# A change to a kernel

A Trainium2 kernel in raw Bass. Each change is traced through the code before it is run; then its result is given, and at the end why.

## The inputs

The reference program's inputs, by name, type and shape:

~~~text
x: float32 [4096, 128]
adj: float32 [4096, 4096]
L0_gnn_W1: float32 [64, 128]
L0_gnn_W2: float32 [64, 64]
L0_gnn_W3: float32 [64, 128]
L0_gnn_U1: float32 [2, 128, 128]
L0_gnn_U2: float32 [2, 128, 128]
L0_gnn_ln_g: float32 [128]
L0_gnn_ln_b: float32 [128]
~~~

## The kernel

This version passes the check below. Parts that the changes do not touch are left out, as marked.

~~~python
import math
from contextlib import ExitStack
import concourse.bass as bass
from concourse import mybir
FP32 = mybir.dt.float32
FP32R = mybir.dt.float32r
BF16 = mybir.dt.bfloat16
INT32 = mybir.dt.int32
ALU = mybir.AluOpType
ACT = mybir.ActivationFunctionType
AX = mybir.AxisListType
def gnn_kernel(
    nc: bass.Bass,
    x: bass.AP,
    xT: bass.AP,
    adj: bass.AP,
    adjT: bass.AP,
    w1: bass.AP,
    w2T: bass.AP,
    w3T: bass.AP,
    u1T: bass.AP,
    u2T: bass.AP,
# ... lines 23 to 25 left out
):
    N, D = x.shape
    DA = w1.shape[0]
    STEPS = u1T.shape[1]
    P = 128
    T = N // P
    BI = adjT.shape[3]
    NB = N // BI
    TB = BI // P
    JT = N // P
    UNIT = 1024
    NU = N // UNIT
    UB = TB * NU
    MU = JT // 2
    CHUNK = 256
    CU = UNIT // CHUNK
    NC8 = NU * CU * 8
    TOP = 64
    ROUNDS = TOP // 8
    SORTS = 2 * ROUNDS
    NS = SORTS // (NU * CU)
    JQ = JT // 4
    assert JT == 2 * UB
    TOP_P = 0.9
    LN_EPS = 1e-5
    SPAN = 10.75
    assert (1 - TOP_P) / N > 2.0 ** -15.5
    FIRST = 10
    FINE = 23
    FLOOR = -20.0
    NONE = 1 << 20
    LOWEST = -1e30
    ctx = ExitStack()
    with ctx:
        def sb(name, shape, dt=FP32):
            return ctx.enter_context(nc.sbuf_tensor(name, shape, dt))
        def pb(name, shape, dt=FP32):
            return ctx.enter_context(nc.psum_tensor(name, shape, dt))
        def sem(name):
            return ctx.enter_context(nc.semaphore(name))
        xa_dram = nc.dram_tensor("xa_dram", [N, D], FP32, kind="Internal").ap()
        list_dram = [nc.dram_tensor(f"list_dram{s}", [N + P, 2], INT32, kind="Internal").ap() for s in range(STEPS)]
        cut_dram = [nc.dram_tensor(f"cut_dram{s}", [N, 1], FP32, kind="Internal").ap() for s in range(STEPS)]
        norm_dram = [nc.dram_tensor(f"norm_dram{s}", [P * T, 1], FP32, kind="Internal").ap() for s in range(STEPS)]
# ... lines 70 to 76 left out
        qA = sb("qA", [P, BI], FP32R)
        qB = sb("qB", [DA + 2, BI], FP32R)
        adj_in = sb("adj_in", [P, 2, JQ, BI])
        nat_in = sb("nat_in", [P, 2, UNIT])
# ... lines 81 to 97 left out
        before = sb("before", [P, P])
# ... lines 99 to 110 left out
        umax = sb("umax", [P, T * NU])
# ... lines 112 to 160 left out
        power = sb("power", [P, TB])
        rowexp = adj_in[:].rearrange("p h a b -> p h (a b)")
        rest = ebuf[:, 0:N // UNIT, :].rearrange("p a b -> p (a b)")
        psL = [pb(f"psL{b}", [P, UNIT]) for b in range(3)]
        psO = pb("psO", [P, BI])
        psT = pb("psT", [P, TB, D])
        psQ = psT[:].rearrange("p t d -> p (t d)")
        psS = psQ
        loaded = sem("loaded")
        ready = sem("ready")
        pool_c = sem("pool_c")
        met = sem("met")
        w_ps, w_sb, z_sb = sem("w_ps"), sem("w_sb"), sem("z_sb")
        chain_v = sem("chain_v")
        sorted_v = sem("sorted_v")
        chain_a = sem("chain_a")
        wiped = sem("wiped")
        stored = sem("stored")
        def step_sems(s):
            names = ["k_ps", "k_act", "k_dve"]
            for phase in ("r", "m"):
                names += [f"{phase}_{name}" for name in (
                    "q_ps", "q_hi", "q_lo",
                    "l_ps", "exp_done",
                    "o_sb", "n_ps", "y_sb",
                    "yt_ps", "yt_sb", "z_ps", "z_add")]
            names += ["umax", "adj_used", "nat_used"]
            names += ["st_rel", "st_prob", "st_half", "st_ehalf", "st_hard", "st_before", "st_place"]
            names += ["listed", "cut_out", "counted"]
            names += ["h_gid", "h_x", "h_ref", "h_xt", "h_xts", "h_q", "h_qhi", "h_qlo", "h_l", "h_exp",
                      "h_flag", "h_flags", "h_mid", "h_log", "h_cut", "h_norm", "h_out", "h_done"]
            names += ["norm_in", "cut_in", "cut_used", "masked", "mixed", "xa_out", "var_sb", "rstd_sb", "res_sb"]
            signals = {name: sem(f"{name}{s}") for name in names}
            for name in ("adj_in", "nat_in"):
                signals[name] = [sem(f"{name}{s}_{k}") for k in range(2)]
            return signals
        S = [step_sems(s) for s in range(STEPS)]
        block = ctx.enter_context(nc.Block())
        LOADS = 10
        def cols(i, w=BI):
            return bass.ds(i * w, w)
        def buffer(k, units):
            return 1 if k == units - 1 and units % 3 == 1 else k % 3
        def user_before(k, units):
            before = [b for b in range(-units, k) if buffer(b % units, units) == buffer(k, units)]
            return before[-1]
        def slot(k, units):
            return k * units // 16
        def features(s):
            return xn if s == 0 else xa
        def flows(s):
            return xn if s == 0 else xf
        @block.sync
        def _(sp):
            for dst, src in ((xn[:], x.rearrange("(t p) d -> p t d", p=P)), (xaT[:], xT), (w1_sb[:], w1),
                             (w2T_sb[:], w2T), (wk[:, 0:DA], w3T), (wk[:, DA:P], w3T), (u_sb[:, 0], u1T),
                             (u_sb[:, 1], u2T), (gain[:], ln_g), (shift[:], ln_b)):
                sp.dma_start(dst, src).then_inc(loaded, 16)
            sp.wait_ge(ready, 1)
            for s in range(STEPS):
                sp.dma_start(list_dram[s].rearrange("(p t) c -> p (t c)", p=P), fresh[:]).then_inc(wiped, 16)
            for s in range(STEPS):
                g = S[s]
                def rank_loads(i, first):
                    for r in range(4):
                        if not (first and r < 2):
                            sp.wait_ge(g["adj_used"], i * 4 + r - 1)
                        sp.dma_start(adj_in[:, r % 2], adjT[i, :, r * JQ:(r + 1) * JQ, :]).then_inc(g["adj_in"][r % 2], 16)
                rank_loads(0, True)
                with sp.Fori(1, NB) as i:
                    rank_loads(i, False)
                sp.wait_ge(g["h_done"], 1)
                sp.dma_start(norm[:], norm_dram[s].rearrange("(p t) o -> p (t o)", p=P)).then_inc(g["norm_in"], 16)
                def mix_loads(i, first):
                    if not first:
                        sp.wait_ge(g["cut_used"], i)
                    rows = cut_dram[s].rearrange("n o -> o n")[:, bass.ds(i * BI, BI)]
                    sp.dma_start(cutA[DA:DA + 1, :], rows).then_inc(g["cut_in"], 16)
                    sp.dma_start(cutA[DA + 1:DA + 2, :], rows).then_inc(g["cut_in"], 16)
                    sp.dma_start(cutB[DA + 1:DA + 2, :], rows).then_inc(g["cut_in"], 16)
                def mix_store(i):
                    if s < STEPS - 1:
                        sp.wait_ge(g["m_y_sb"], i + 1)
                        sp.dma_start(xa_dram[bass.ds(i * BI, BI), :].rearrange("(t p) d -> p t d", p=P),
                                     xa[:, bass.ds(i * TB, TB), :]).then_inc(g["xa_out"], 16)
                    else:
                        sp.wait_ge(g["res_sb"], i + 1)
                        sp.dma_start(out[bass.ds(i * BI, BI), :].rearrange("(t p) d -> p t d", p=P),
                                     t1[:]).then_inc(stored, 16)
# ... lines 250 to 258 left out
        def _(pool):
            n = 0
            def link(ins):
                nonlocal n
                n += 1
                ins.then_inc(pool_c, 1)
                pool.wait_ge(pool_c, n)
# ... lines 266 to 281 left out
            for s in range(STEPS):
                g = S[s]
                source = x if s == 0 else xa_dram
                if s == 0:
                    pool.wait_ge(wiped, 16 * STEPS)
                for i in range(NB):
                    pool.wait_ge(g["st_place"], i + 1)
                    rows = slice(i * TB, (i + 1) * TB)
                    with nc.allow_non_contiguous_dma(reason="cuts go out in row order"):
# ... lines 291 to 300 left out
                if s > 0:
                    pool.wait_ge(S[s - 1]["xa_out"], 16 * NB)
                pool.wait_ge(g["cut_out"], 32 * NB)
                pool.wait_ge(g["counted"], 1)
                tiles = pool.value_load(count[0:1, 0:1], min_val=1, max_val=T)
                def gather(n):
                    pool.dma_start(gid[:], list_dram[s][bass.ds(n * P, P), :]).then_inc(g["h_gid"], 16)
                    pool.wait_ge(g["h_gid"], n * 16 + 16)
                    pool.sem_inc(met, 1)
                    for dst, src in ((xg, source), (href, cut_dram[s])):
                        nc.gpsimd.indirect_dma_start(
                            out=dst[:], out_offset=None, in_=src,
                            in_offset=bass.IndirectOffsetOnAxis(ap=gid[:, 0:1], axis=0),
                            bounds_check=N - 1, oob_is_err=False).then_inc(g["h_x"], 16)
# ... lines 315 to 336 left out
                if s == STEPS - 1:
                    with pool.Fori(0, NB) as i:
                        for ln in range(2):
                            pool.wait_ge(g["var_sb"], i * 2 + ln + 1)
                            nc.gpsimd.tensor_tensor(rstd[:], var[:], power[:], ALU.pow).then_inc(g["rstd_sb"], 1)
        @block.tensor
        def _(pe):
            pe.wait_ge(loaded, 16 * LOADS)
            nc.tensor.matmul(psQ[:, 0:DA], w1_sb[:], w2T_sb[:], start=True, stop=True).then_inc(w_ps, 1)
            pe.wait_ge(w_sb, 1)
            pe.wait_ge(ready, 2)
            for s in range(STEPS):
                g = S[s]
                xs, fs = features(s), flows(s)
                if s > 0:
                    pe.wait_ge(S[s - 1]["m_z_add"], NB)
                nc.tensor.matmul(psQ, wk[:], xaT[:, 0:BI], start=True, stop=True).then_inc(g["k_ps"], 1)
                with pe.Fori(1, NB) as i:
                    pe.wait_ge(g["k_dve"], i)
                    nc.tensor.matmul(psQ, wk[:], xaT[:, cols(i)], start=True, stop=True).then_inc(g["k_ps"], 1)
                pe.wait_ge(g["k_dve"], NB)
                def finish_transpose(ph, i):
                    pe.wait_ge(g[f"{ph}_o_sb"], i + 1)
                    for t in range(TB):
                        last = nc.tensor.transpose(psT[:, t, :], oT[:, t * P:(t + 1) * P], ident[:])
                    last.then_inc(g[f"{ph}_n_ps"], 1)
                def finish_back(ph, i):
                    pe.wait_ge(g[f"{ph}_y_sb"], i + 1)
                    for t in range(TB):
                        last = nc.tensor.transpose(psT[:, t, :], yn[:, t, :], ident[:])
                    last.then_inc(g[f"{ph}_yt_ps"], 1)
                def finish_u(ph, i):
                    pe.wait_ge(g[f"{ph}_yt_sb"], i + 1)
                    for t in range(TB):
                        last = nc.tensor.matmul(psT[:, t, :], yT[:, t * P:(t + 1) * P],
                                                u_sb[:, 0 if ph == "r" else 1, s, :], start=True, stop=True)
                    last.then_inc(g[f"{ph}_z_ps"], 1)
                def rank_q(i):
                    nc.tensor.matmul(psQ, wq[:], xaT[:, cols(i)], start=True, stop=True).then_inc(g["r_q_ps"], 1)
                def rank_block(i, prev, more):
                    def adj_part(j):
                        r = j // JQ
                        if j % JQ == 0:
                            pe.wait_ge(g["adj_in"][r % 2], (i * 2 + r // 2) * 16 + 16)
                        last = nc.tensor.matmul(psO[:], fs[:, j, :], adj_in[:, r % 2, j % JQ, :],
                                                start=(j == 0), stop=(j == JT - 1))
                        if j % JQ == JQ - 1:
                            last.then_inc(g["adj_used"], 1)
                    pe.wait_ge(g["r_q_lo"], i + 1)
                    for t in range(TB):
                        for u in range(NU):
                            k = t * NU + u
                            if not (prev is None and user_before(k, UB) < 0):
                                pe.wait_ge(g["r_exp_done"], i * UB + user_before(k, UB) + 1)
                            for hb in range(2):
                                c = (u * 2 + hb) * BI
                                o = psL[buffer(k, UB)][:, hb * BI:(hb + 1) * BI]
                                nc.tensor.matmul(o, qA[:, t * P:(t + 1) * P], kA[:, c:c + BI], start=True, stop=False)
                                last = nc.tensor.matmul(o, qB[0:DA, t * P:(t + 1) * P], kB[0:DA, c:c + BI],
                                                        start=False, stop=True)
                            last.then_inc(g["r_l_ps"], 1)
                            if k == 1:
                                if prev is not None:
                                    pe.wait_ge(g["r_o_sb"], i)
                                adj_part(0)
                                adj_part(1)
                            if k > 0:
                                adj_part(2 * k)
                                adj_part(2 * k + 1)
                            if k == UB - 1 and more:
                                if prev is not None:
                                    pe.wait_ge(g["st_place"], prev + 1)
                                rank_q(i + 1)
                            if prev is not None:
                                if k == slot(2, UB):
                                    finish_transpose("r", prev)
                                if k == slot(7, UB):
                                    finish_back("r", prev)
                                if k == slot(10, UB):
                                    finish_u("r", prev)
                                if k == slot(14, UB):
                                    pe.wait_ge(g["r_z_add"], prev + 1)
                                    ranks(prev)
                def ranks(i):
                    pe.wait_ge(g["st_hard"], i + 1)
                    nc.tensor.matmul(psS[:, 0:TB], before[:], hard[:], start=True, stop=True)
                    nc.tensor.matmul(psS[:, TB:2 * TB], ones[:], hard[:], start=True, stop=True).then_inc(g["st_before"], 1)
                rank_q(0)
                rank_block(0, None, True)
                with pe.Fori(1, NB - 1) as i:
                    rank_block(i, i - 1, True)
                rank_block(NB - 1, NB - 2, False)
                pe.wait_ge(g["st_place"], NB - 1)
                finish_transpose("r", NB - 1)
                finish_back("r", NB - 1)
                finish_u("r", NB - 1)
                pe.wait_ge(g["r_z_add"], NB)
                ranks(NB - 1)
                pe.wait_ge(g["counted"], 1)
                tiles = pe.value_load(count[0:1, 0:1], min_val=1, max_val=T)
                def prepare(n):
                    pe.wait_ge(g["h_x"], n * 32 + 32)
                    nc.tensor.transpose(psT[:, 0, :], xg[:], ident[:]).then_inc(g["h_xt"], 1)
                    pe.wait_ge(g["h_xts"], n + 1)
                    nc.tensor.matmul(psQ[:, 0:P], wq[:], oT[:, 0:P], start=True, stop=True).then_inc(g["h_q"], 1)
                    pe.wait_ge(g["h_qlo"], n + 1)
                    for u in range(NU):
                        if u >= 3:
                            pe.wait_ge(g["h_exp"], n * NU + u - 2)
                        for hb in range(2):
                            cc = (u * 2 + hb) * BI
                            o = psL[u % 3][:, hb * BI:(hb + 1) * BI]
                            nc.tensor.matmul(o, qA[:, 0:P], kA[:, cc:cc + BI], start=True, stop=False)
                            last = nc.tensor.matmul(o, qB[0:DA, 0:P], kB[0:DA, cc:cc + BI], start=False, stop=True)
                        last.then_inc(g["h_l"], 1)
                    pe.wait_ge(g["h_exp"], n * NU + NU)
                prepare(0)
# ... lines 454 to 458 left out
                def mix_q(i):
                    nc.tensor.matmul(psQ, wq[:], xaT[:, cols(i)], start=True, stop=True).then_inc(g["m_q_ps"], 1)
                def mix_block(i, prev, more):
                    def logits(u):
                        if not (prev is None and u < 2):
                            pe.wait_ge(g["m_exp_done"], i * MU + u - 1)
                        for hb in range(2):
                            j = 2 * u + hb
                            o = psL[u % 2][:, hb * BI:(hb + 1) * BI]
                            nc.tensor.matmul(o, kA[:, j * P:(j + 1) * P], qA[:], start=True, stop=False)
                            last = nc.tensor.matmul(o, kB[:, j * P:(j + 1) * P], qB[:], start=False, stop=True)
                        last.then_inc(g["m_l_ps"], 1)
                    def weigh(u):
                        pe.wait_ge(g["masked"], i * MU + u + 1)
                        if u == 0 and prev is not None:
                            pe.wait_ge(g["m_o_sb"], i)
                        for hb in range(2):
                            j = 2 * u + hb
                            last = nc.tensor.matmul(psO[:], xs[:, j, :], ekept[:, u % 2, hb * BI:(hb + 1) * BI],
                                                    start=(j == 0), stop=(j == JT - 1))
                        last.then_inc(g["mixed"], 1)
                    pe.wait_ge(g["m_q_lo"], i + 1)
                    LAG = 2
                    for u in range(MU):
                        logits(u)
                        if u >= LAG:
                            weigh(u - LAG)
                        if prev is not None:
                            if u == slot(3, MU):
                                finish_transpose("m", prev)
                            if u == slot(6, MU):
                                finish_back("m", prev)
                            if u == slot(9, MU):
                                finish_u("m", prev)
                            if u == slot(14, MU):
                                pe.wait_ge(g["m_z_add"], prev + 1)
                    if more:
                        mix_q(i + 1)
                    for u in range(MU - LAG, MU):
                        weigh(u)
                mix_q(0)
                mix_block(0, None, True)
                with pe.Fori(1, NB - 1) as i:
                    mix_block(i, i - 1, True)
                mix_block(NB - 1, NB - 2, False)
                finish_transpose("m", NB - 1)
                finish_back("m", NB - 1)
                finish_u("m", NB - 1)
        @block.scalar
        def _(act):
            act.wait_ge(w_ps, 1)
            nc.scalar.copy(wq[:, 0:DA], psQ[:, 0:DA])
            nc.scalar.copy(wq[:, DA:P], psQ[:, 0:DA]).then_inc(w_sb, 1)
            for s in range(STEPS):
                g = S[s]
                with act.Fori(0, NB) as i:
                    act.wait_ge(g["k_ps"], i + 1)
                    nc.scalar.copy(kA[:, cols(i)], psQ)
                    nc.scalar.copy(kB[0:DA, cols(i)], psQ[0:DA, :]).then_inc(g["k_act"], 1)
                def q_hi(ps, sb_, i):
                    act.wait_ge(ps, i + 1)
                    nc.scalar.copy(qA[:], psQ).then_inc(sb_, 1)
                def o_copy(ph, i):
                    if ph == "r":
                        act.wait_ge(g["adj_used"], i * 4 + 4)
                    else:
                        act.wait_ge(g["mixed"], i * MU + MU)
                    nc.scalar.copy(oT[:], psO[:]).then_inc(g[f"{ph}_o_sb"], 1)
                def y_copy(ph, i):
                    act.wait_ge(g[f"{ph}_yt_ps"], i + 1)
                    src = psT[:, :, :].rearrange("p t d -> p (t d)")
                    if ph == "m" and s < STEPS - 1:
                        nc.scalar.copy(xaT[:, cols(i)], src)
                    nc.scalar.copy(yT[:], src).then_inc(g[f"{ph}_yt_sb"], 1)
                def stats_prob(i):
                    act.wait_ge(g["st_rel"], i + 1)
                    nc.scalar.activation(ue[:], ud[:], ACT.Exp)
                    nc.scalar.activation(prob[:], rel[:], ACT.Exp).then_inc(g["st_prob"], 1)
                def stats_half(i):
                    act.wait_ge(g["st_half"], i + 1)
                    nc.scalar.activation(ehalf[:], half[:], ACT.Exp).then_inc(g["st_ehalf"], 1)
                def nat_load(i, k):
                    rows = adj[bass.ds(i * BI + (k // NU) * P, P), (k % NU) * UNIT:(k % NU + 1) * UNIT]
                    act.dma_start(nat_in[:, k % 2], rows).then_inc(g["nat_in"][k % 2], 16)
                def rank_block(i, prev, more):
                    for t in range(TB):
                        for u in range(NU):
                            k = t * NU + u
                            act.wait_ge(g["umax"], i * UB + k + 1)
                            ps = psL[buffer(k, UB)]
                            nc.scalar.activation(ps[:], ps[:], ACT.Exp, bias=umax[:, bass.ds(i * UB + k, 1)],
                                                 scale=1.0, accum_out=usum[:, bass.ds(i * UB + k, 1)]).then_inc(g["r_exp_done"], 1)
                            if s == 0:
                                act.wait_ge(g["nat_in"][k % 2], (i * (UB // 2) + k // 2) * 16 + 16)
                                nc.scalar.activation(nat_in[:, k % 2, :], nat_in[:, k % 2, :], ACT.Copy,
                                                     accum_out=rsum[:, bass.ds(i * UB + k, 1)]).then_inc(g["nat_used"], 1)
                                if k < UB - 2 or more:
                                    act.wait_ge(g["nat_used"], i * UB + k + 1)
                                    nat_load(i + (k + 2) // UB, (k + 2) % UB)
                            if k == UB - 3 and more:
                                q_hi(g["r_q_ps"], g["r_q_hi"], i + 1)
                            if k == UB - 2:
                                o_copy("r", i)
                            if prev is not None:
                                if k == slot(4, UB):
                                    stats_prob(prev)
                                if k == slot(8, UB):
                                    y_copy("r", prev)
                                if k == slot(12, UB):
                                    stats_half(prev)
                if s == 0:
                    nat_load(0, 0)
                    nat_load(0, 1)
                q_hi(g["r_q_ps"], g["r_q_hi"], 0)
                rank_block(0, None, True)
                with act.Fori(1, NB - 1) as i:
                    rank_block(i, i - 1, True)
                rank_block(NB - 1, NB - 2, False)
                stats_prob(NB - 1)
                y_copy("r", NB - 1)
                stats_half(NB - 1)
                act.wait_ge(g["counted"], 1)
                tiles = act.value_load(count[0:1, 0:1], min_val=1, max_val=T)
                def prepare(n):
                    act.wait_ge(g["h_xt"], n + 1)
                    nc.scalar.copy(oT[:, 0:P], psT[:, 0, :]).then_inc(g["h_xts"], 1)
                    act.wait_ge(g["h_q"], n + 1)
                    nc.scalar.copy(qA[:, 0:P], psQ[:, 0:P]).then_inc(g["h_qhi"], 1)
                    act.wait_ge(g["h_x"], n * 32 + 32)
                    turn = n % 2
                    for u in range(NU):
                        act.wait_ge(g["h_l"], n * NU + u + 1)
                        nc.scalar.activation(rowexp[:, bass.ds(turn, 1), u * UNIT:(u + 1) * UNIT].rearrange("p o a -> p (o a)"),
                                             psL[u % 3][:], ACT.Exp, bias=href[:], scale=1.0,
                                             accum_out=hsum[:, bass.ds(turn, 1), u]).then_inc(g["h_exp"], 1)
                prepare(0)
                with act.Fori(0, tiles) as c:
                    prepare(c + 1)
                    act.wait_ge(g["h_mid"], c + 1)
                    act.wait_ge(g["h_ref"], c + 1)
                    nc.scalar.activation(hlog[:], hmid[:], ACT.Ln).then_inc(g["h_log"], 1)
                    act.wait_ge(g["h_log"], c + 1)
                    nc.scalar.activation(hcut[:], hlog[:], ACT.Identity, bias=href_out[:], scale=-1.0).then_inc(g["h_cut"], 1)
                def mix_block(i, prev, more):
                    for u in range(MU):
                        act.wait_ge(g["m_l_ps"], i * MU + u + 1)
                        if not (prev is None and u < 2):
                            act.wait_ge(g["masked"], i * MU + u - 1)
                        nc.scalar.activation(eraw[:, u % 2, :], psL[u % 2][:], ACT.Exp).then_inc(g["m_exp_done"], 1)
                        if prev is not None and u == slot(7, MU):
                            y_copy("m", prev)
                    if more:
                        q_hi(g["m_q_ps"], g["m_q_hi"], i + 1)
                    o_copy("m", i)
# ... lines 613 to 619 left out
        def _(dve):
            linked = [0]
            sorting = [0]
            def fresh_chain():
                dve.sem_clear(chain_v)
                linked[0] = 0
            def link(ins):
                linked[0] += 1
                ins.then_inc(chain_v, 1)
                dve.wait_ge(chain_v, linked[0])
            def arrived(sem_, value):
                dve.wait_ge(sem_, value)
                dve.sem_inc(chain_v, 1)
                linked[0] += 1
# ... lines 634 to 636 left out
            dve.wait_ge(ready, 2)
            v.tensor_copy(z[:], xn[:])
            v.memset(cutB[DA:DA + 1, :], 0.0)
            v.memset(oT[:, 0:1], 1.0)
            v.memset(restart[:], 1.0)
            v.memset(t1[:], 1.0)
            link(v.memset(base[:], 0.0))
            v.memset(restart[:, :, 0:1], 0.0)
            link(v.tensor_copy(kB[DA:DA + 2, :].rearrange("p (b c) -> p b c", c=BI),
                               t1[DA:DA + 2, :, :].rearrange("p t d -> p (t d)").unsqueeze(1).to_broadcast([2, NB, BI])))
            for s in range(STEPS):
                g = S[s]
                with dve.Fori(0, NB) as i:
                    dve.wait_ge(g["k_act"], i + 1)
                    v.tensor_tensor(kA[DA:P, cols(i)], psQ[DA:P, :], kA[DA:P, cols(i)].bitcast(FP32),
                                    ALU.subtract).then_inc(g["k_dve"], 1)
                def bc(ap, n):
                    return ap.unsqueeze(2).to_broadcast([P, TB, n])
                def q_lo(hi, lo, i):
                    dve.wait_ge(hi, i + 1)
                    v.tensor_tensor(qB[0:DA, :], psQ[0:DA, :], qA[0:DA, :].bitcast(FP32), ALU.subtract).then_inc(lo, 1)
                def z_add(ph, i):
                    dve.wait_ge(g[f"{ph}_z_ps"], i + 1)
                    zb = z[:, bass.ds(i * TB, TB), :]
                    v.tensor_tensor(zb, psT[:], zb, ALU.add).then_inc(g[f"{ph}_z_add"], 1)
                def flow_y(i):
                    rb = rinv[:, bass.ds(i * TB, TB)]
                    if s == 0:
                        dve.wait_ge(g["nat_used"], (i + 1) * UB)
                    dve.wait_ge(g["r_n_ps"], i + 1)
                    link(v.tensor_tensor(t2[:], psT[:], flows(s)[:, bass.ds(i * TB, TB), :], ALU.add))
                    if s == 0:
                        link(v.tensor_reduce(s4[:], rsum[:, bass.ds(i * TB * NU, TB * NU)].rearrange("p (t u) -> p t u", u=NU),
                                             AX.X, ALU.add))
                        link(v.tensor_scalar(s4[:], s4[:], 1.0, None, ALU.add))
                        link(v.reciprocal(rb, s4[:]))
                    link(v.tensor_tensor(yn[:], t2[:], bc(rb, D), ALU.mult))
                    if s < STEPS - 1:
                        link(v.tensor_copy(xf[:, bass.ds(i * TB, TB), :], yn[:]))
                    dve.sem_inc(g["r_y_sb"], 1)
                def stats_rel(i):
                    link(v.tensor_copy(mx[:], top[:, :, 0]))
                    v.tensor_tensor(rel[:], top[:], bc(mx[:], TOP), ALU.subtract)
                    v.scalar_tensor_tensor(out=ud[:].rearrange("p (t u) -> p t u", u=NU),
                                           in0=umax[:, bass.ds(i * UB, UB)].rearrange("p (t u) -> p t u", u=NU),
                                           scalar=-1.0, in1=bc(mx[:], NU), op0=ALU.mult, op1=ALU.subtract)
                    link(v.tensor_tensor(c8r[:], c8[:], mx[:], ALU.subtract))
                    dve.sem_inc(g["st_rel"], 1)
                def stats_cut(i):
                    dve.wait_ge(g["st_prob"], i + 1)
                    link(v.scalar_tensor_tensor(out=ue[:], in0=usum[:, bass.ds(i * UB, UB)], scalar=TOP_P, in1=ue[:],
                                                op0=ALU.mult, op1=ALU.mult))
                    v.tensor_reduce(target[:], ue[:].rearrange("p (t u) -> p t u", u=NU), AX.X, ALU.add)
                    link(v.tensor_tensor_scan(cum[:].rearrange("p t k -> p (t k)"), restart[:].rearrange("p t k -> p (t k)"),
                                              prob[:].rearrange("p t k -> p (t k)"), 0.0, ALU.mult, ALU.add))
                    link(v.tensor_tensor(cum[:], cum[:], prob[:], ALU.subtract))
                    link(v.tensor_tensor(keep[:], cum[:], bc(target[:], TOP), ALU.is_lt))
                def stats_bounds(i):
                    v.tensor_copy(hard[:], keep[:, :, TOP - 1])
                    link(v.tensor_tensor(cum[:], rel[:], keep[:], ALU.mult))
                    link(v.tensor_reduce(low[:], cum[:], AX.X, ALU.min))
                    link(v.scalar_tensor_tensor(out=cum[:], in0=keep[:], scalar=LOWEST, in1=rel[:], op0=ALU.mult, op1=ALU.add))
                    link(v.tensor_reduce(under[:], cum[:], AX.X, ALU.max))
                    link(v.tensor_scalar(under[:], under[:], FLOOR, None, ALU.max))
                def stats_kept(i):
                    link(v.tensor_tensor(keep[:], rel[:], bc(low[:], TOP), ALU.is_ge))
                    v.tensor_tensor(s4[:], c8r[:], low[:], ALU.is_ge)
                    link(v.tensor_tensor(cum[:], keep[:], prob[:], ALU.mult))
                    link(v.tensor_reduce(kept[:], cum[:], AX.X, ALU.add))
                    link(v.tensor_tensor(hard[:], hard[:], s4[:], ALU.max))
                    link(v.tensor_tensor(s4[:], low[:], under[:], ALU.add))
                    link(v.tensor_scalar(half[:], s4[:], 0.5, None, ALU.mult))
                    link(v.reciprocal(kept[:], kept[:]))
                    dve.sem_inc(g["st_half"], 1)
                    dve.sem_inc(g["st_hard"], 1)
                def stats_place(i):
                    dve.wait_ge(g["st_ehalf"], i + 1)
                    dve.wait_ge(g["st_before"], i + 1)
                    link(v.scalar_tensor_tensor(out=half[:], in0=hard[:], scalar=-1.0, in1=half[:], op0=ALU.add, op1=ALU.mult))
                    v.tensor_tensor(ncut[:, bass.ds(i * TB, TB)], half[:], mx[:], ALU.subtract)
                    v.tensor_tensor(norm[:, bass.ds(i * TB, TB)], ehalf[:], kept[:], ALU.mult)
                    link(v.tensor_copy(low[:], psS[:, TB:2 * TB]))
                    link(v.tensor_tensor_scan(s4[:], restart[:, 0, 1:1 + TB], low[:], base[:, 0:1], ALU.mult, ALU.add))
                    link(v.tensor_copy(base[:], s4[:, TB - 1:TB]))
                    link(v.tensor_tensor(s4[:], s4[:], low[:], ALU.subtract))
                    link(v.tensor_tensor(s4[:], psS[:, 0:TB], s4[:], ALU.add))
                    link(v.scalar_tensor_tensor(out=s4[:], in0=hard[:], scalar=-float(NONE), in1=s4[:], op0=ALU.mult, op1=ALU.add))
                    link(v.tensor_scalar(place[:, bass.ds(i * TB, TB)], s4[:], float(NONE), None, ALU.add))
                    dve.sem_inc(g["st_place"], 1)
                def sort_step(t, n):
                    c = cand[:, t % 2, :]
                    if n > 0:
                        dve.wait_ge(sorted_v, sorting[0])
                    if n == 0:
                        ins = v.tensor_reduce(c8[:, t:t + 1], c.rearrange("p (c e) -> p c e", e=8)[:, :, 7], AX.X, ALU.max)
                    elif n % 2 == 1:
                        ins = v.max(top[:, t, 4 * n - 4:4 * n + 4], c)
                    else:
                        ins = v.match_replace(c, top[:, t, 4 * n - 8:4 * n], c, LOWEST)
                    sorting[0] += 1
                    ins.then_inc(sorted_v, 1)
                def sort_over():
                    dve.wait_ge(sorted_v, sorting[0])
                def rank_block(i, prev, more):
                    fresh_chain()
                    dve.sem_clear(sorted_v)
                    sorting[0] = 0
                    for t in range(TB):
                        for u in range(NU):
                            k = t * NU + u
                            arrived(g["r_l_ps"], i * UB + k + 1)
                            for c in range(CU):
                                at = (u * CU + c) * 8
                                last = v.max(cand[:, t % 2, at:at + 8], psL[buffer(k, UB)][:, c * CHUNK:(c + 1) * CHUNK])
                                if c == CU - 1:
                                    linked[0] += 1
                                    last.then_inc(chain_v, 1)
                                if prev is not None or t > 0:
                                    for n in range(NS):
                                        sort_step((t - 1) % TB, (u * CU + c) * NS + n)
                            dve.wait_ge(chain_v, linked[0])
                            at = u * CU * 8
                            v.tensor_reduce(umax[:, bass.ds(i * UB + k, 1)],
                                            cand[:, t % 2, at:at + CU * 8].rearrange("p (c e) -> p c e", e=8)[:, :, 0],
                                            AX.X, ALU.max, negate=True).then_inc(g["umax"], 1)
                            if u == NU - 1:
                                sort_over()
                            if prev is not None:
                                if k == NU - 1:
                                    stats_rel(prev)
                                if k == slot(5, UB):
                                    flow_y(prev)
                                if k == slot(8, UB):
                                    stats_cut(prev)
                                if k == slot(9, UB):
                                    stats_bounds(prev)
                                if k == slot(10, UB):
                                    stats_kept(prev)
                                if k == slot(12, UB):
                                    z_add("r", prev)
                                if k == slot(13, UB):
                                    stats_place(prev)
                            if k == UB - 2 and more:
                                q_lo(g["r_q_hi"], g["r_q_lo"], i + 1)
                q_lo(g["r_q_hi"], g["r_q_lo"], 0)
                rank_block(0, None, True)
                with dve.Fori(1, NB - 1) as i:
                    rank_block(i, i - 1, True)
                rank_block(NB - 1, NB - 2, False)
                for n in range(SORTS):
                    sort_step(TB - 1, n)
                sort_over()
                stats_rel(NB - 1)
                flow_y(NB - 1)
                stats_cut(NB - 1)
                stats_bounds(NB - 1)
                stats_kept(NB - 1)
                z_add("r", NB - 1)
                stats_place(NB - 1)
                link(v.tensor_scalar(s4[:, 0:1], base[:], 0.5 * P - 0.5, 1.0 / P, ALU.add, ALU.mult))
                link(v.tensor_scalar(count[:], s4[:, 0:1], 1.0, None, ALU.max))
                link(v.memset(base[:], 0.0))
                dve.sem_inc(g["counted"], 1)
                tiles = dve.value_load(count[0:1, 0:1], min_val=1, max_val=T)
                def prepare(n):
                    dve.wait_ge(g["h_qhi"], n + 1)
                    v.tensor_tensor(qB[0:DA, 0:P], psQ[0:DA, 0:P], qA[0:DA, 0:P].bitcast(FP32), ALU.subtract).then_inc(g["h_qlo"], 1)
                few = top[:].rearrange("p t k -> p (t k)")[:, 0:NC8]
                factor = [math.exp(SPAN / 2 ** k) for k in range(FINE + 1)]
                def above(weights, out):
                    link(v.scalar_tensor_tensor(out=out, in0=weights, scalar=htry[:], in1=weights,
                                                op0=ALU.is_ge, op1=ALU.mult, accum_out=habove[:]))
                def below(weights, out):
                    link(v.scalar_tensor_tensor(out=out, in0=weights, scalar=htry[:], in1=weights,
                                                op0=ALU.is_lt, op1=ALU.mult, accum_out=hrest[:]))
                def bisect(weights, out, target, k, last):
                    above(weights, out)
                    up = factor[k] if last else factor[k + 1]
                    link(v.tensor_scalar(hstep[:], habove[:], target[:], up - up / factor[k], ALU.is_ge, ALU.mult))
                    link(v.scalar_tensor_tensor(out=htry[:], in0=hstep[:], scalar=up / factor[k], in1=htry[:],
                                                op0=ALU.add, op1=ALU.mult))
                def lower_end(weights, out):
                    link(v.tensor_scalar(htry[:], htry[:], 1.0 / factor[FINE], None, ALU.mult))
                    above(weights, out)
                    link(v.tensor_tensor(hmid[:], htry[:], hround[:, 0:1], ALU.mult))
# ... lines 822 to 873 left out
                def cut_rows(i):
                    dve.wait_ge(g["cut_in"], i * 48 + 48)
                    link(v.tensor_copy(cuth[DA:DA + 2, :], cutA[DA:DA + 2, :]))
                    link(v.scalar_tensor_tensor(out=qB[DA:DA + 2, :], in0=cuth[DA:DA + 2, :].bitcast(FP32), scalar=sign[DA:DA + 2, :],
                                                in1=cutB[DA:DA + 2, :], op0=ALU.mult, op1=ALU.add))
                    dve.sem_inc(g["cut_used"], 1)
                def mix_q_lo(i):
                    dve.wait_ge(g["m_q_hi"], i + 1)
                    v.tensor_tensor(qB[0:DA, :], psQ[0:DA, :], qA[0:DA, :].bitcast(FP32), ALU.subtract)
                    cut_rows(i)
                    dve.sem_inc(g["m_q_lo"], 1)
                def attend_y(i):
                    dve.wait_ge(g["m_n_ps"], i + 1)
                    link(v.tensor_tensor(yn[:], psT[:], bc(norm[:, bass.ds(i * TB, TB)], D), ALU.mult))
                    if s < STEPS - 1:
                        link(v.tensor_copy(xa[:, bass.ds(i * TB, TB), :], yn[:]))
                    dve.sem_inc(g["m_y_sb"], 1)
                def layer_norm(i, ln, src, dst):
                    link(v.tensor_reduce(mean[:], src, AX.X, ALU.add))
                    link(v.tensor_scalar(mean[:], mean[:], 1.0 / D, None, ALU.mult))
                    link(v.tensor_tensor(dst, src, bc(mean[:], D), ALU.subtract))
                    link(v.tensor_tensor(t2[:], dst, dst, ALU.mult))
                    link(v.tensor_reduce(var[:], t2[:], AX.X, ALU.add))
                    link(v.tensor_scalar(var[:], var[:], 1.0 / D, LN_EPS, ALU.mult, ALU.add))
                    dve.sem_inc(g["var_sb"], 1)
                    dve.wait_ge(g["rstd_sb"], i * 2 + ln + 1)
                    link(v.tensor_tensor(dst, dst, bc(rstd[:], D), ALU.mult))
                def result(i):
                    arrived(g["m_z_add"], i + 1)
                    layer_norm(i, 0, z[:, bass.ds(i * TB, TB), :], t1[:])
                    link(v.tensor_tensor(t1[:], t1[:], gain[:].unsqueeze(1).to_broadcast([P, TB, D]), ALU.mult))
                    link(v.tensor_tensor(t1[:], t1[:], shift[:].unsqueeze(1).to_broadcast([P, TB, D]), ALU.add))
                    link(v.tensor_tensor(yn[:], t1[:], xn[:, bass.ds(i * TB, TB), :], ALU.add))
                    layer_norm(i, 1, yn[:], t1[:])
                    dve.sem_inc(g["res_sb"], 1)
                def mix_block(i, prev, more):
                    fresh_chain()
                    for u in range(MU):
                        dve.wait_ge(g["m_exp_done"], i * MU + u + 1)
                        if not (prev is None and u < 2):
                            dve.wait_ge(g["mixed"], i * MU + u - 1)
                        v.scalar_tensor_tensor(out=ekept[:, u % 2, :], in0=eraw[:, u % 2, :], scalar=1.0, in1=eraw[:, u % 2, :],
                                               op0=ALU.is_ge, op1=ALU.mult).then_inc(g["masked"], 1)
                        if prev is not None:
                            if u == slot(4, MU):
# ... lines 919 to 925 left out
                    if more:
                        mix_q_lo(i + 1)
                dve.wait_ge(g["norm_in"], 16)
                mix_q_lo(0)
                mix_block(0, None, True)
# ... lines 931 to 937 left out
BI = 512
def kernel(x, adj, L0_gnn_W1, L0_gnn_W2, L0_gnn_W3, L0_gnn_U1, L0_gnn_U2, L0_gnn_ln_g, L0_gnn_ln_b):
# ... lines 940 to 958 left out
    for name, a in arrays.items():
        a = np.ascontiguousarray(a)
        sent[f"in_{name}"] = a
        args.append(nc.dram_tensor(f"in_{name}", a.shape, mybir.dt.from_np(a.dtype), kind="ExternalInput").ap())
    result = nc.dram_tensor("out", (n, d), FP32, kind="ExternalOutput").ap()
# ... lines 964 to 967 left out
~~~

## The check

Each version is built for the chip and then run in the instruction-level simulator with its race detector on. The run must end, and the outputs must be finite and agree with the reference within bounds. A version can fail by a data race, a semaphore race, a deadlock, NaN or inf, wrong values, a read of memory that it has not written, or a refusal by the build. The simulator fills memory that was never written with NaN and refuses most reads of bytes that still belong to an earlier tile.

## Change 1, to the kernel above

~~~diff
--- before.py
+++ after.py
@@ -184,14 +184,16 @@
                     "l_ps", "exp_done",
                     "o_sb", "n_ps", "y_sb",
                     "yt_ps", "yt_sb", "z_ps", "z_add")]
-            names += ["umax", "adj_used", "nat_used"]
+            names += ["r_q_hi2", "r_q_lo2", "umax", "adj_used"]
             names += ["st_rel", "st_prob", "st_half", "st_ehalf", "st_hard", "st_before", "st_place"]
             names += ["listed", "cut_out", "counted"]
             names += ["h_gid", "h_x", "h_ref", "h_xt", "h_xts", "h_q", "h_qhi", "h_qlo", "h_l", "h_exp",
                       "h_flag", "h_flags", "h_mid", "h_log", "h_cut", "h_norm", "h_out", "h_done"]
-            names += ["norm_in", "cut_in", "cut_used", "masked", "mixed", "xa_out", "var_sb", "rstd_sb", "res_sb"]
+            names += ["norm_in", "cut_in", "cut_used", "masked", "mixed"]
+            names += ["xa_out"] if s < STEPS - 1 else ["var_sb", "rstd_sb", "res_sb"]
+            names += ["nat_used"] if s == 0 else []
             signals = {name: sem(f"{name}{s}") for name in names}
-            for name in ("adj_in", "nat_in"):
+            for name in ("adj_in", "nat_in")[:1 if s > 0 else 2]:
                 signals[name] = [sem(f"{name}{s}_{k}") for k in range(2)]
             return signals
         S = [step_sems(s) for s in range(STEPS)]
@@ -384,8 +386,14 @@
                             last.then_inc(g["adj_used"], 1)
                     pe.wait_ge(g["r_q_lo"], i + 1)
                     for t in range(TB):
+                        if t == TB - 1:
+                            pe.wait_ge(g["r_q_lo2"], i + 1)
                         for u in range(NU):
                             k = t * NU + u
+                            if k == UB - 3 and more:
+                                if prev is not None:
+                                    pe.wait_ge(g["st_place"], prev + 1)
+                                rank_q(i + 1)
                             if not (prev is None and user_before(k, UB) < 0):
                                 pe.wait_ge(g["r_exp_done"], i * UB + user_before(k, UB) + 1)
                             for hb in range(2):
@@ -403,18 +411,15 @@
                             if k > 0:
                                 adj_part(2 * k)
                                 adj_part(2 * k + 1)
-                            if k == UB - 1 and more:
-                                if prev is not None:
-                                    pe.wait_ge(g["st_place"], prev + 1)
-                                rank_q(i + 1)
                             if prev is not None:
                                 if k == slot(2, UB):
+                                    pe.wait_ge(g["r_q_lo2"], i + 1)
                                     finish_transpose("r", prev)
                                 if k == slot(7, UB):
                                     finish_back("r", prev)
-                                if k == slot(10, UB):
+                                if k == slot(9, UB):
                                     finish_u("r", prev)
-                                if k == slot(14, UB):
+                                if k == slot(12, UB):
                                     pe.wait_ge(g["r_z_add"], prev + 1)
                                     ranks(prev)
                 def ranks(i):
@@ -515,9 +520,9 @@
                     act.wait_ge(g["k_ps"], i + 1)
                     nc.scalar.copy(kA[:, cols(i)], psQ)
                     nc.scalar.copy(kB[0:DA, cols(i)], psQ[0:DA, :]).then_inc(g["k_act"], 1)
-                def q_hi(ps, sb_, i):
+                def q_hi(ps, sb_, i, first=0, last=TB):
                     act.wait_ge(ps, i + 1)
-                    nc.scalar.copy(qA[:], psQ).then_inc(sb_, 1)
+                    nc.scalar.copy(qA[:, first * P:last * P], psQ[:, first * P:last * P]).then_inc(sb_, 1)
                 def o_copy(ph, i):
                     if ph == "r":
                         act.wait_ge(g["adj_used"], i * 4 + 4)
@@ -555,21 +560,24 @@
                                 if k < UB - 2 or more:
                                     act.wait_ge(g["nat_used"], i * UB + k + 1)
                                     nat_load(i + (k + 2) // UB, (k + 2) % UB)
-                            if k == UB - 3 and more:
-                                q_hi(g["r_q_ps"], g["r_q_hi"], i + 1)
+                            if k == UB - 4 and more:
+                                q_hi(g["r_q_ps"], g["r_q_hi"], i + 1, 0, TB - 1)
                             if k == UB - 2:
                                 o_copy("r", i)
+                            if k == UB - 1 and more:
+                                q_hi(g["r_q_ps"], g["r_q_hi2"], i + 1, TB - 1, TB)
                             if prev is not None:
                                 if k == slot(4, UB):
                                     stats_prob(prev)
-                                if k == slot(8, UB):
+                                if k == slot(6, UB):
                                     y_copy("r", prev)
-                                if k == slot(12, UB):
+                                if k == slot(9, UB):
                                     stats_half(prev)
                 if s == 0:
                     nat_load(0, 0)
                     nat_load(0, 1)
-                q_hi(g["r_q_ps"], g["r_q_hi"], 0)
+                q_hi(g["r_q_ps"], g["r_q_hi"], 0, 0, TB - 1)
+                q_hi(g["r_q_ps"], g["r_q_hi2"], 0, TB - 1, TB)
                 rank_block(0, None, True)
                 with act.Fori(1, NB - 1) as i:
                     rank_block(i, i - 1, True)
@@ -652,9 +660,10 @@
                                     ALU.subtract).then_inc(g["k_dve"], 1)
                 def bc(ap, n):
                     return ap.unsqueeze(2).to_broadcast([P, TB, n])
-                def q_lo(hi, lo, i):
+                def q_lo(hi, lo, i, first, last):
                     dve.wait_ge(hi, i + 1)
-                    v.tensor_tensor(qB[0:DA, :], psQ[0:DA, :], qA[0:DA, :].bitcast(FP32), ALU.subtract).then_inc(lo, 1)
+                    c = slice(first * P, last * P)
+                    v.tensor_tensor(qB[0:DA, c], psQ[0:DA, c], qA[0:DA, c].bitcast(FP32), ALU.subtract).then_inc(lo, 1)
                 def z_add(ph, i):
                     dve.wait_ge(g[f"{ph}_z_ps"], i + 1)
                     zb = z[:, bass.ds(i * TB, TB), :]
@@ -764,21 +773,24 @@
                             if prev is not None:
                                 if k == NU - 1:
                                     stats_rel(prev)
-                                if k == slot(5, UB):
+                                if k == slot(4, UB):
                                     flow_y(prev)
+                                if k == slot(6, UB):
+                                    stats_cut(prev)
+                                if k == slot(7, UB):
+                                    stats_bounds(prev)
                                 if k == slot(8, UB):
-                                    stats_cut(prev)
+                                    stats_kept(prev)
                                 if k == slot(9, UB):
-                                    stats_bounds(prev)
-                                if k == slot(10, UB):
-                                    stats_kept(prev)
-                                if k == slot(12, UB):
                                     z_add("r", prev)
-                                if k == slot(13, UB):
+                                if k == slot(11, UB):
                                     stats_place(prev)
-                            if k == UB - 2 and more:
-                                q_lo(g["r_q_hi"], g["r_q_lo"], i + 1)
-                q_lo(g["r_q_hi"], g["r_q_lo"], 0)
+                            if k == UB - 3 and more:
+                                q_lo(g["r_q_hi"], g["r_q_lo"], i + 1, 0, TB - 1)
+                            if k == 0 and prev is not None:
+                                q_lo(g["r_q_hi2"], g["r_q_lo2"], i, TB - 1, TB)
+                q_lo(g["r_q_hi"], g["r_q_lo"], 0, 0, TB - 1)
+                q_lo(g["r_q_hi2"], g["r_q_lo2"], 0, TB - 1, TB)
                 rank_block(0, None, True)
                 with dve.Fori(1, NB - 1) as i:
                     rank_block(i, i - 1, True)
~~~

### Trace

1. Hunks in order.
 - `step_sems`: adds `r_q_hi2` and `r_q_lo2`; `nat_used` and `nat_in` exist only at s == 0, `xa_out` only before the last step, and `var_sb`, `rstd_sb`, `res_sb` only in the last step.
 - PE `rank_block`: waits on `r_q_lo2` at t == TB-1; `rank_q(i + 1)` moves from the end of k = UB-1 to the front of k = UB-3; an `r_q_lo2` wait precedes `finish_transpose`; `finish_u` goes from slot 10 to 9 and `ranks` from 14 to 12.
 - ACT: `q_hi` takes column bounds; quarters 0–2 are copied at k = UB-4 and quarter 3 at k = UB-1; `y_copy` moves to slot 6, `stats_half` to 9; two calls are issued back to back before block 0.
 - DVE: `q_lo` takes bounds; the first three quarters come at k = UB-3, the last at k = 0 of the next block; the stats calls move earlier; two calls precede block 0.

2. Sizes. BI = 512, so TB = 4. UB = 4·NU. In the passing code `rank_q` at UB-1 waits `st_place`, which needs `ranks` at slot(14) to have been issued, so slot(14) must be below UB-1; this excludes UB = 4 and 8. The sorts need NU·CU·NS = 16 with CU = 4, so NU = 4, UB = 16, N = 4096, NB = 8, and slot(k) = k. psL takes 6 banks, psO one, and psT, psQ, psS share the last bank (a D of 128 gives 512 fp32 columns).

3. Are the removed semaphores used anywhere? `nat_used` is touched by ACT under `if s == 0` and by `flow_y` under the same test. `S[s - 1]["xa_out"]` names an earlier step, which has it. Pool uses `var_sb` only under `s == STEPS - 1`. The callers of `result` are in partly left-out lines. The per-step count falls from 71 to at most 70. Closed for the printed lines.

4. Does the PE/ACT/DVE order for prev close into a cycle? A middle block:
 - PE k=2 waits `r_q_lo2` ≥ i+1, given by DVE at k=0, which needs `r_q_hi2` from ACT at k=15 of the previous block.
 - DVE k=4 `flow_y` takes `r_n_ps` from PE k=2; PE k=7 `finish_back` takes `r_y_sb`; ACT k=6 `y_copy` waits for that PE work. PE logits 7 need only exp 4, so ACT parked after exp 6 blocks nothing.
 - PE k=9 `finish_u` takes `r_yt_sb`; its logits need exp 6. DVE k=9 `z_add` takes `r_z_ps`, after having signalled umax 9.
 - DVE k=8 gives `st_half` and `st_hard`; ACT k=9 gives `st_ehalf`. PE logits 12 need exp 9, whose umax precedes `z_add`. PE k=12 `ranks` gives `st_before`; DVE k=11 `stats_place` consumes it; PE at the front of k=13 then passes `st_place` ≥ prev+1.
 - ACT k=12 waits `r_q_ps`, issued at that point; DVE k=13 waits `r_q_hi` from ACT k=12.
 No edge goes back. Block 0 has no prev work, and the last block skips `rank_q`.

5. Could the new qA and qB quarters overwrite operands still in use? `rank_q(i+1)` follows logits 0–12 on PE, and the Trainium skill's TensorE page states that matmuls complete in program order. So `r_q_ps` implies that columns 0:384 (k = 0–11) are finished before ACT writes them. Quarter 3 is read at k = 12–15; ACT copies it after exp 15, whose `umax` followed `r_l_ps` for 15. DVE writes qB 384:512 in the next block after `arrived` on its k=0, later than logits 15. New data are covered by `r_q_lo` at block start and by `r_q_lo2` at k=2 or k=12. These are closed.

6. Is the shared bank overwritten early? After `rank_q(i+1)` the next PE writer is `finish_transpose` at k=2, behind `r_q_lo2` ≥ i+1. In block 0 the `t == TB - 1` wait for `r_q_lo2` ≥ 1 stands before `rank_q(1)`. Before that, `st_place` is raised after the linked psS reads. The last block's tail starts with lo2 already at NB. No early write.

7. Do the moved stats lose operands? `stats_rel` stays at k=3, before the sort for tile 0 writes `top` and `c8` again at k=4. `st_prob` comes from ACT k=4 and is used at DVE k=6. `half` is read by ACT before `st_ehalf`, then changed by DVE. `yn` and `yT` are rewritten only after a whole later hand-over. Nothing is lost.

8. What of two engines reading psQ at once? In steady state, DVE issues `q_lo(i+1)` at k=13, then the reductions that raise umax 14 and 15; ACT's `q_hi2` copy stands behind exp 15. The skill gives VectorE a strict FIFO, and umax 15 sits behind further chain waits, so the copy falls after that DVE read. DVE `q_lo2` waits `r_q_hi2`, the increment of the ACT copy itself. Ordered.

9. The first trip has no exp 15. ACT runs
 `q_hi(g["r_q_ps"], g["r_q_hi"], 0, 0, TB - 1)` and then
 `q_hi(g["r_q_ps"], g["r_q_hi2"], 0, TB - 1, TB)`.
 The second waits only `r_q_ps` ≥ 1, already true, so it starts reading psQ[0:128, 384:512] at once. The first one's increment makes `r_q_hi` = 1, which releases DVE's
 `q_lo(g["r_q_hi"], g["r_q_lo"], 0, 0, TB - 1)`,
 a read of psQ[0:DA, 0:384]. Does any semaphore place the ACT copy before or after this DVE read? `r_q_hi2` is waited only by the following `q_lo`, and ACT waits nothing from DVE here. So no line orders them.

10. The columns differ, yet the bank is the same and the quadrants of partitions 0 up to DA are shared. The PSUM page of the Trainium skill counts ScalarE reads against VectorE reads in one bank and quadrant as a collision, disjoint columns included, with wrong data for the readers. Before the change one ACT copy covered all of psQ and its increment released DVE, so the two reads were apart. The overlap recurs at the head of every step s.

11. Other legality: the slices are multiples of 128 columns, fp32 reads from PSUM into SBUF, with one PSUM input to the `tensor_tensor`. Fine.

12. Weighing. Deadlock, overwritten operands and semaphore reuse all close. One fault stays open: the unordered ACT and DVE reads of the psQ bank at the first block of each step, caused by splitting `q_hi` into two back-to-back calls. It touches no common bytes, so if only overlapping bytes with a write count, the version would pass; by the bank rule it is a conflict. The forecast is a data race of the PSUM bank kind, with moderate confidence.

Verdict before the run: it fails with a data race (chance of passing: 42 in 100).

### Result

The version failed with a data race.

~~~text
PsumBankConflict: PSUM bank conflict (core 0): DVE READ(psT) and the earlier Activation READ(psT) both use PSUM bank 7, partitions 0-31, and nothing orders them: the earlier instruction is Activation instruction #22 and engine DVE is only synchronized with Activation instructions through #21.
Prior Instruction I-2848 : ACT TensorCopy wait:S[r_q_ps0]>=1 out=[dt.float32r@qA_set+384:[[512, 128], [1, 128]]] in=[dt.float32@psT_set+384:[[512, 128], [1, 128]]]  update:S[r_q_hi20]++1
Current Instruction I-4455 : DVE TensorTensor wait:S[r_q_hi0]>=1 out=[dt.float32r@qB_set:[[512, 64], [1, 384]]] in=[dt.float32@psT_set:[[512, 64], [1, 384]], dt.float32@qA_set:[[512, 64], [1, 384]]] op=AluOpType.subtract  update:S[r_q_lo0]++1
~~~

## Trying a fix

Step 9 found it: Activation #22, I-2848, is the second opening `q_hi`, raising `r_q_hi2` of step 0; I-4455 is DVE's first `q_lo`, whose `r_q_hi0` reaches only #21. ACT must await `r_q_lo`, whose increment follows DVE's bank read; every step's opening shares this line.

~~~diff
--- before.py
+++ after.py
@@ -578,4 +578,5 @@
                     nat_load(0, 1)
                 q_hi(g["r_q_ps"], g["r_q_hi"], 0, 0, TB - 1)
+                act.wait_ge(g["r_q_lo"], 1)
                 q_hi(g["r_q_ps"], g["r_q_hi2"], 0, TB - 1, TB)
                 rank_block(0, None, True)
~~~

The three opening reads become a chain: `r_q_hi`, `r_q_lo`, `r_q_hi2`. DVE's first `q_lo` needs only the first ACT copy, so no cycle forms. The second `r_q_lo` increment follows the counted one on DVE, so the new wait brings no semaphore race. In later blocks `umax` 15 already places the quarter-3 copy after `q_lo`. The remaining risk is a fault hidden in the moved stats or `rank_q` order, which recounting did not find. Chance of passing: 88 in 100.

The patched version passed the check.

The run confirms that the patched opening passes the check; the version was not run on a chip. The patch cures the fault: ACT's second copy follows DVE's first read in each step. It gives up that overlap in the opening alone. "ACT must await `r_q_lo`" is too strong: DVE's first `q_lo` could wait for `r_q_hi2` instead, a form that was not run. The opening has four reads of psQ, not three: DVE's second `q_lo` waits for `r_q_hi2` and ends the chain. No printed line elsewhere shows the same slip.

## Why change 1 failed

The deciding rule is on the Trainium skill's PSUM page: two engines may not use one bank and quadrant at once, reads against reads and disjoint columns included. In the passing kernel a single copy of all of psQ raised `r_q_hi`, so DVE began after it. A chip would be harmed too where the reads overlap: the page measures `PSUM_COLLISION` and mostly wrong data for colliding readers.

The trace in hindsight. The forecast was right, and by the real cause. Steps 9 and 10 decided it, and both hold: 9 found the missing order, 10 applied the bank rule to reads of disjoint columns. The doubt in step 12, whether disjoint reads count, is settled by the message. The patched version passes with the stage order and hand-overs of steps 4 to 8 unchanged, which agrees with their closures in the simulator, step 8's ordering of the k = 13 read before the k = 15 copy included. That the overlap recurs at later steps s follows from the code; the message names only step 0. Step 3 left the callers of `result` to partly left-out lines.

To carry over. When one PSUM read that releases another engine is split into pieces with separate semaphores, check that each later piece is ordered against the other engine's accesses to the same bank and quadrant, reads included. Check the unrolled first trip apart from the steady loop, since there the pieces are issued back to back.
